# A change to a kernel

A Trainium2 kernel in raw Bass. Each change is traced through the code before it is run; then its result is given, and at the end why.

## The inputs

From the reference program:

~~~python
kernel_name = 'mk_xattn_seq_d1_seqx_r4_2f63df'
_drawn_inputs = setup_inputs
def setup_inputs(seed: int=0):
    np.random.seed(seed)
    _w = jnp.asarray
    def _rec_inputs():
        import jax
        import jax.numpy as jnp
        _rk = jax.random.key(seed)
        x = -0.0003929 + 0.9999 * jax.random.normal(jax.random.fold_in(_rk, 1), (8, 512, 256), jnp.float32)
        _lenS = 512 - jax.random.randint(jax.random.fold_in(_rk, 7), (8,), 0, max(1, 512 // 4) + 1, jnp.int32)
        _lenS2 = 512 - jax.random.randint(jax.random.fold_in(_rk, 8), (8,), 0, max(1, 512 // 4) + 1, jnp.int32)
        _ctx_1024P = jax.random.normal(jax.random.fold_in(_rk, 11), (8, 16, 256), jnp.float32)
        _ctx_1024c = jax.random.dirichlet(jax.random.fold_in(_rk, 511), 0.3 * jnp.ones((16,), jnp.float32), (8, 512))
        _ctx_1024t = jnp.einsum('bsk,bkd->bsd', _ctx_1024c, _ctx_1024P)
        _ctx_1024t = _ctx_1024t * jax.lax.rsqrt(jnp.mean(jnp.square(_ctx_1024t)) + 1e-12) * 0.953939
        ctx_1024 = 0.000227908 + 0.99994 * (_ctx_1024t + 0.3 * jax.random.normal(jax.random.fold_in(_rk, 611), (8, 512, 256), jnp.float32))
        itok_BxS_0_255 = jax.random.randint(jax.random.fold_in(_rk, 12), (8, 512), 0, 64, jnp.int32)
        return (x, ctx_1024, itok_BxS_0_255)
    x, ctx_1024, itok_BxS_0_255 = _rec_inputs()
    def _L0_xattn_setup():
        import jax, jax.numpy as jnp
        import numpy as np
        import math
        EPS_RMS = 1.1920929e-07
        EPS_DEN = 1e-06
        def rmsnorm(x, gamma):
            ms = jnp.mean(x * x, axis=-1, keepdims=True)
            return x * jax.lax.rsqrt(ms + EPS_RMS) * gamma
        key = jax.random.key(seed)
        ks = jax.random.split(key, 8)
        B, T, K, D = (4, 1024, 64, 256)
        x_tokens = jax.random.normal(ks[0], (B, T, D), dtype=jnp.float32)
        ctx = jax.random.normal(ks[1], (B, K, D), dtype=jnp.float32)
        idx = jnp.sort(jax.random.randint(ks[2], (B, T), 0, K), axis=-1)
        s = 1.0 / math.sqrt(D)
        Wq = jax.random.normal(ks[3], (D, D), dtype=jnp.float32) * s
        Wk = jax.random.normal(ks[4], (D, D), dtype=jnp.float32) * s
        Wv = jax.random.normal(ks[5], (D, D), dtype=jnp.float32) * s
        Wo = jax.random.normal(ks[6], (D, D), dtype=jnp.float32) * s
        return {'x_tokens': x_tokens, 'ctx': ctx, 'ctx_index_per_token': idx, 'gamma_q': jnp.ones((D,), jnp.float32), 'gamma_kv': jnp.ones((D,), jnp.float32), 'Wq': Wq, 'Wk': Wk, 'Wv': Wv, 'Wo': Wo}
    _L0_xattn_all = _L0_xattn_setup()
    _L0_xattn_in = {k: v for k, v in _L0_xattn_all.items() if k in ('gamma_q', 'gamma_kv', 'Wq', 'Wk', 'Wv', 'Wo')}
    del _L0_xattn_all
    return {'x': x, 'ctx_1024': ctx_1024, 'itok_BxS_0_255': itok_BxS_0_255, 'L0_xattn_gamma_q': _L0_xattn_in['gamma_q'], 'L0_xattn_gamma_kv': _L0_xattn_in['gamma_kv'], 'L0_xattn_Wq': _L0_xattn_in['Wq'], 'L0_xattn_Wk': _L0_xattn_in['Wk'], 'L0_xattn_Wv': _L0_xattn_in['Wv'], 'L0_xattn_Wo': _L0_xattn_in['Wo']}
def setup_inputs(seed=0):
    import zlib
    import numpy as np
    out = dict(_drawn_inputs(seed))
    spreads = {'L0_xattn_gamma_q': (1.0, 0.2), 'L0_xattn_gamma_kv': (1.0, 0.2)}
    factors = {}
    for name, (base, spread) in spreads.items():
        noise = np.random.default_rng([zlib.crc32(name.encode()), seed]).standard_normal(out[name].shape)
        drawn = base * np.exp(spread * noise) if base else spread * noise
        out[name] = jnp.asarray(drawn.astype(out[name].dtype))
    for name, factor in factors.items():
        out[name] = (out[name] * factor).astype(out[name].dtype)
    return out
~~~

## The kernel

This version passes the check below. Parts that the changes do not touch are left out, as marked.

~~~python
from contextlib import ExitStack
import concourse.bass as bass
from concourse import mybir
F32 = mybir.dt.float32
F32R = mybir.dt.float32r
I32 = mybir.dt.int32
ALU = mybir.AluOpType
ACT = mybir.ActivationFunctionType
AX = mybir.AxisListType
B, S, D, H = 8, 512, 256, 16
HD = D // H
P = 128
KC = D // P
TPB = S // P
NT = B * TPB
NP = NT // 2
WIN = 3
BLK = 64
ROWS = BLK + WIN - 1
NBLK = S // BLK + 2
# ... lines 21 to 24 left out
AHEAD = 2
# ... lines 26 to 39 left out
    for sem, n in waits:
# ... lines 41 to 51 left out
def window_attention(nc, x_rows, x_cols, ctx_rows, ctx_cols, idx_cols, idx_all, gammas, wq, wkv, wo, out):
    with ExitStack() as stack:
        def sb(name, shape, dt=F32):
            return stack.enter_context(nc.sbuf_tensor(name, shape, dt))
        def pb(name, shape):
            return stack.enter_context(nc.psum_tensor(name, shape, F32))
        def sem(name):
            return stack.enter_context(nc.semaphore(name))
        wq_hl = sb("wq_hl", [P, 2, KC, D], F32R)
        wkv_hl = sb("wkv_hl", [P, 2, KC, 2 * D], F32R)
# ... lines 62 to 67 left out
        idx_sb = sb("idx_sb", [P, NT], I32)
# ... lines 69 to 71 left out
        outside = sb("outside", [P, 1])
        path_flag = sb("path_flag", [1, 1], I32)
# ... lines 74 to 88 stand in the diff
        idx_bc = sb("idx_bc", [P, S], I32)
        onehot = sb("onehot", [P, NBLK, P], F32R)
        onehot_near = onehot[:, 0:2 * TPB, :].rearrange("p (u i) t -> p u (i t)", u=2)
        cT = sb("cT", [P, NBLK, KC * ROWS])
        cT_hl = sb("cT_hl", [P, 2, KC, ROWS], F32R)
        c_rows = sb("c_rows", [P, NBLK, D])
        c_sq = sb("c_sq", [ROWS, D])
# ... lines 96 to 102 left out
        c_rms = sb("c_rms", [ROWS, NBLK])
        shift = sb("shift", [P, WIN, P])
        first_rms = sb("first_rms", [P, WIN])
        kv_hi = sb("kv_hi", [ROWS, 2 * D], F32R)
        kv_lo = sb("kv_lo", [ROWS, 2 * D], F32R)
        table = sb("table", [P, NBLK, WIN, 2 * D], F32R)
        x_sq = sb("x_sq", [P, D])
# ... lines 110 to 119 left out
        wv = sb("wv", [P, 2, 2 * WIN * D])
        aT_hl = sb("aT_hl", [P, 2, 2, 2, KC, P], F32R)
# ... lines 122 to 125 left out
        score_tile = by_tile(score)
        w_tile = by_tile(w_sb)
# ... lines 128 to 134 stand in the diff
        first_hl = table[:, B, :, :].rearrange("p j n -> p (j n)").rearrange("p (x j k m) -> p x j k m", x=2, j=WIN, k=KC)
        first_cT = cT[:, 0, :].rearrange("p (k r) -> p k r", k=KC)
        cT_sq = c_rows[:, :, :].rearrange("p u d -> p (u d)")[:, 0:B * KC * ROWS].rearrange(
            "p (u k r) -> p u k r", u=B, k=KC)
        k_ps = pb("k_ps", [P, 2, 512])
        v_ps = pb("v_ps", [P, 2, 512])
        q_ps = pb("q_ps", [P, 512])
        a_ps = pb("a_ps", [P, 512])
        o_ps = pb("o_ps", [P, 512])
# ... lines 144 to 150 stand in the diff
        norm_ps = [bank[0:ROWS, at:at + 2 * B].rearrange("r (n u) -> r n u", n=2) for bank, at in ((q_ps, 256), (a_ps, 256))]
        idx_here = sem("idx_here")
        wkv_here = sem("wkv_here")
        wq_here = sem("wq_here")
        wo_here = sem("wo_here")
        wkv_high = sem("wkv_high")
        wkv_split = sem("wkv_split")
# ... lines 158 to 166 left out
        row_step = sem("row_step")
# ... lines 168 to 171 left out
        ctx_var = sem("ctx_var")
        ctx_root = sem("ctx_root")
        rms_step = sem("rms_step")
        ctx_rms = sem("ctx_rms")
        cT_high = sem("cT_high")
        cT_split = sem("cT_split")
        kv_ready = sem("kv_ready")
        hi_ready = sem("hi_ready")
        lo_ready = sem("lo_ready")
        table_loaded = sem("table_loaded")
        x_squared = sem("x_squared")
        stored = sem("stored")
        spread_here = sem("spread_here")
# ... lines 185 to 190 stand in the diff
        cT_squared = sem("cT_squared")
        squares_summed = sem("squares_summed")
        shift_ready = sem("shift_ready")
        shifted = sem("shifted")
# ... lines 195 to 202 stand in the diff
        pair_q = sem("pair_q")
        tile_k = sem("tile_k")
# ... lines 205 to 270 left out
        def _(sp):
# ... lines 272 to 276 left out
                sp.dma_start(x_batch[:, b, :, :], x_rows[b]).then_inc(x_loaded, 16)
            sp.dma_start(idx_sb[:, :], idx_all).then_inc(idx_here, 16)
# ... lines 279 to 291 stand in the diff
                         ctx_cols[AHEAD:B, 1].rearrange("b p k r -> p b (k r)")).then_inc(ctx_loaded, 16)
            sp.dma_start(wo_raw[:, :, :], wo).then_inc(wo_here, 16)
            def place_table(u, slot):
                dst = table[:, slot, :, :]
                for j in range(WIN):
                    sp.dma_start(dst[0:BLK, j, :].bitcast(F32), kv_hi[j:j + BLK, :].bitcast(F32)).then_inc(table_loaded, 16)
                sp.wait_ge(lo_ready, u + 1)
                for j in range(WIN):
                    sp.dma_start(dst[BLK:P, j, :].bitcast(F32), kv_lo[j:j + BLK, :].bitcast(F32)).then_inc(table_loaded, 16)
# ... lines 301 to 326 left out
            def other():
# ... lines 328 to 367 left out
                for b in range(B - 2, B):
                    store(b, 0)
                    store(b, 2)
                sp.wait_ge(stored, 16 * 2 * B)
            either(sp, near, other)
        @block.gpsimd
# ... lines 374 to 381 stand in the diff
            for j in range(WIN):
                last = nc.gpsimd.affine_select(out=shift[:, j, :].rearrange("p (h r) -> p h r", h=2),
                                               in_=ones[:, :].rearrange("p (h r) -> p h r", h=2),
                                               compare_op=ALU.is_equal, fill=0.0, base=-j,
                                               pattern=[[0, 2], [-1, BLK]], channel_multiplier=1)
            last.then_inc(shift_ready, 1)
# ... lines 388 to 393 left out
            def near():
# ... lines 395 to 414 left out
                def weigh_last(s):
                    n = WIN * D
                    pool.wait_ge(tile_v_copied, NT)
                    pool.wait_ge(pair_aT, NP - 2)
                    pool.wait_ge(pair_w, NP)
                    nc.gpsimd.tensor_tensor(
                        wv[:, 1, s * n:(s + 1) * n].rearrange("p (a d) -> p a d", d=HD),
                        v_sb[:, 1, s * n:(s + 1) * n].rearrange("p (a d) -> p a d", d=HD),
                        w_sb[:, 1, s * WIN * H:(s + 1) * WIN * H].unsqueeze(2).to_broadcast([P, WIN * H, HD]),
                        ALU.mult).then_inc(last_wv[s], 1)
                def residual(g):
# ... lines 426 to 432 stand in the diff
                split_wo()
                for g in range(NP):
                    if g + 2 < NP:
# ... lines 436 to 443 left out
            def other():
# ... lines 445 to 456 left out
                def body(b):
                    for i in range(TPB):
# ... lines 459 to 470 left out
                        elif not is_first(b) or i == 3:
                            residual(t - 3, (i + 1) % TPB)
                over_batches(pool, body)
# ... lines 474 to 479 stand in the diff
                act.wait_ge(ctx_var, g + 1)
                nc.scalar.activation(c_root[:, slots], c_var[:, slots], ACT.Sqrt).then_inc(ctx_root, 1)
            def wkv_hi(k):
                nc.scalar.activation(wkv_hl[:, 0, k, :], wkv_raw[:, k, :], ACT.Copy,
                                     scale=gkv_sb[:, k:k + 1]).then_inc(wkv_high, 1)
            def wq_hi():
                act.wait_ge(wq_here, 16)
                for k in range(KC):
                    last = nc.scalar.activation(wq_hl[:, 0, k, :], wq_raw[:, k, :], ACT.Copy, scale=gq_sb[:, k:k + 1])
                last.then_inc(wq_high, 1)
            def near():
                def context_high(u):
                    if u >= 2:
                        act.wait_ge(kv_ready, u)
                    nc.scalar.activation(cT_hl[:, 0, :, :].rearrange("p k r -> p (k r)"), cT[:, u, :],
                                         ACT.Copy).then_inc(cT_high, 1)
                def context_root_square(g, slots):
                    act.wait_ge(rms_step, 4 * g + 1)
                    nc.scalar.activation(norm_ps[g][:, 0, 0:slots.stop - slots.start], c_r0[:, slots],
                                         ACT.Square).then_inc(rms_step, 1)
                def kv_high(u):
                    act.wait_ge(kv_ready, u + 1)
                    act.wait_ge(ctx_rms, 1 if u < AHEAD else 2)
                    if u >= 2:
                        act.wait_ge(table_loaded, (u - 1) * 32 * WIN)
                    nc.scalar.activation(kv_hi[:, :], kv_ps[0:ROWS, :], ACT.Copy,
                                         scale=c_rms[:, u:u + 1]).then_inc(hi_ready, 1)
                def first_columns_high(j):
                    act.wait_ge(ctx_first, 16)
# ... lines 509 to 520 stand in the diff
                        act.wait_ge(q_done, g - 1)
                    nc.scalar.activation(xT_hl[:, g % 2, 0].rearrange("p s k t -> p (s k t)"),
                                         xT[:, g % 2].rearrange("p s k t -> p (s k t)"), ACT.Copy).then_inc(cols_high, 1)
                def make_onehot(b):
                    bank = v_ps[:, 1, :] if b == 0 else kv_ps[:, :]
                    act.wait_ge(spread_done, b + 1)
                    if b >= 2:
                        act.wait_ge(tile_v, TPB * (b - 1))
                    nc.scalar.activation(onehot_near[:, b % 2, :], bank, ACT.Relu, bias=one_less[:, :]).then_inc(onehot_made, 1)
                def query_copy(g):
                    act.wait_ge(q_done, g + 1)
                    if g >= 2:
                        act.wait_ge(tile_prod, 2 * (g - 1))
                    nc.scalar.activation(q_sb[:, g % 2, :], q_ps[:, :], ACT.Copy).then_inc(pair_q, 1)
# ... lines 535 to 564 left out
                def attention_high_last(s):
                    act.wait_ge(last_aT[s], 1)
                    act.wait_ge(pair_o, NP - 2)
                    nc.scalar.activation(aT_hl[:, 1, 0, s].rearrange("p k t -> p (k t)"), v_ps[:, s, 0:D],
                                         ACT.Copy).then_inc(last_ahigh[s], 1)
                def copy_out(g):
# ... lines 571 to 573 left out
                    nc.scalar.activation(o_sb[:, g % 2, :], o_ps[:, :], ACT.Copy).then_inc(pair_copied, 1)
                for j in range(WIN):
# ... lines 576 to 618 stand in the diff
                copy_out(NP - 2)
                attention_high_last(1)
            def other():
# ... lines 622 to 632 left out
                def kv_high(g, u, slot):
# ... lines 634 to 637 left out
                    nc.scalar.activation(kv_hi[:, :], kv_ps[0:ROWS, :], ACT.Copy,
                                         scale=c_rms[:, slot:slot + 1]).then_inc(hi_ready, 1)
                def columns_high(t, i, loads):
                    act.wait_ge(xT_loaded[i // 2], loads)
                    nc.scalar.activation(xT_hl[:, i // 2, 0, i % 2], xT[:, i // 2, i % 2], ACT.Copy).then_inc(xT_high, 1)
# ... lines 643 to 665 left out
                def body(b):
# ... lines 667 to 672 left out
                    for i in range(TPB):
# ... lines 674 to 690 left out
                        nc.scalar.activation(v_tile[:, i, :], v_win[:, 0:WIN * D], ACT.Copy).then_inc(v_copied, 1)
# ... lines 692 to 697 left out
                    attention_high(t, t, a_bank(t))
# ... lines 699 to 705 stand in the diff
            dve.wait_ge(outside_step, 1)
            nc.vector.tensor_scalar(above[:, :], idx_max[:, :], float(BLK - 1), None, ALU.is_gt).then_inc(outside_step, 1)
            dve.wait_ge(outside_step, 2)
            nc.vector.scalar_tensor_tensor(outside[:, :], idx_min[:, :], 0.0, above[:, :], ALU.is_lt,
# ... lines 710 to 720 stand in the diff
            def ctx_variance(g, slots, sums):
                if not is_first(g):
                    dve.wait_ge(ctx_rms, g)
                nc.vector.tensor_scalar(c_var[:, slots], sums, 1.0 / D, EPS_RMS, ALU.mult, ALU.add).then_inc(ctx_var, 1)
            def wkv_low(k):
                dve.wait_ge(wkv_high, k + 1)
                nc.vector.scalar_tensor_tensor(wkv_hl[:, 1, k, :], wkv_raw[:, k, :], gkv_sb[:, k:k + 1],
                                               wkv_hl[:, 0, k, :].bitcast(F32), ALU.mult, ALU.subtract).then_inc(wkv_split, 1)
            def wq_low():
                dve.wait_ge(wq_high, 1)
                for k in range(KC):
                    last = nc.vector.scalar_tensor_tensor(wq_hl[:, 1, k, :], wq_raw[:, k, :], gq_sb[:, k:k + 1],
                                                          wq_hl[:, 0, k, :].bitcast(F32), ALU.mult, ALU.subtract)
                last.then_inc(wq_split, 1)
            def context_low(u, slot):
                dve.wait_ge(cT_high, u)
                nc.vector.tensor_tensor(cT_hl[:, 1, :, :].rearrange("p k r -> p (k r)"), cT[:, slot, :],
                                        cT_hl[:, 0, :, :].rearrange("p k r -> p (k r)").bitcast(F32),
                                        ALU.subtract).then_inc(cT_split, 1)
            def kv_low(u, slot):
                dve.wait_ge(hi_ready, u + 1)
                nc.vector.scalar_tensor_tensor(kv_lo[:, :], kv_ps[0:ROWS, :], c_rms[:, :].unsqueeze(2)[:, slot, :],
                                               kv_hi[:, :].bitcast(F32), ALU.mult, ALU.subtract).then_inc(lo_ready, 1)
            def near():
                def first_columns_low(j):
                    dve.wait_ge(first_cT_high, j + 1)
                    nc.vector.tensor_tensor(
                        first_hl[:, 1, j, :, :].rearrange("p k (h r) -> p k h r", h=2),
# ... lines 749 to 759 stand in the diff
                        dve.wait_ge(ctx_root, g + 1)
                        nc.vector.reciprocal(c_r0[:, slots], c_root[:, slots]).then_inc(rms_step, 1)
                    def near_one():
                        dve.wait_ge(rms_step, 4 * g + 2)
                        nc.vector.tensor_tensor(c_vr[:, slots], square_of, c_var[:, slots], ALU.mult).then_inc(rms_step, 1)
                    def correction():
                        dve.wait_ge(rms_step, 4 * g + 3)
                        nc.vector.tensor_scalar(fix, c_vr[:, slots], -0.5, 1.5, ALU.mult, ALU.add).then_inc(rms_step, 1)
                    def corrected():
                        dve.wait_ge(rms_step, 4 * g + 4)
# ... lines 770 to 787 stand in the diff
                                            AX.X, ALU.add).then_inc(summed, 1)
                def bound(g):
                    dve.wait_ge(summed, g + 1)
                    dve.wait_ge(x_squared, 2 * g + 2)
                    nc.vector.scalar_tensor_tensor(den_max[:, :, :], x_ss[:, g % 2, :].unsqueeze(2).to_broadcast([P, 2, H]),
                                                   DEN_LEAST, den_ps, ALU.add, ALU.max).then_inc(bounded, 1)
# ... lines 794 to 804 left out
                def product(g, s):
                    dve.wait_ge(pair_q, g + 1)
                    dve.wait_ge(tile_k, 2 * g + s + 1)
                    if g >= 1 and s == 0:
                        dve.wait_ge(scored, g)
                    nc.vector.tensor_tensor(
                        prod[:, s, :].rearrange("p (j d) -> p j d", j=WIN),
                        k_win[:, 0:WIN * D].rearrange("p (j d) -> p j d", j=WIN),
                        q_sb[:, g % 2, s * D:(s + 1) * D].unsqueeze(1).to_broadcast([P, WIN, D]),
                        ALU.mult).then_inc(tile_prod, 1)
# ... lines 815 to 829 left out
                def weigh_last(s):
                    n = WIN * D
                    dve.wait_ge(tile_v_copied, NT - 1)
                    dve.wait_ge(pair_aT, NP - 2)
                    dve.wait_ge(pair_w, NP)
                    nc.vector.tensor_tensor(
                        wv[:, 1, s * n:(s + 1) * n].rearrange("p (a d) -> p a d", d=HD),
                        v_sb[:, 1, s * n:(s + 1) * n].rearrange("p (a d) -> p a d", d=HD),
                        w_sb[:, 1, s * WIN * H:(s + 1) * WIN * H].unsqueeze(2).to_broadcast([P, WIN * H, HD]),
                        ALU.mult).then_inc(last_wv[s], 1)
                def residual_last(s):
# ... lines 841 to 885 stand in the diff
                normalize(NP - 1)
                weigh_last(0)
                attention_low(NP - 2)
# ... lines 889 to 892 left out
            def other():
                def ctx_norms(g, slots):
# ... lines 895 to 1006 left out
        def _(pe):
# ... lines 1008 to 1012 left out
            def project(to, columns, weights_hl, which=range(len(PARTS))):
                for n in which:
                    x, y = PARTS[n]
                    for k in range(KC):
                        last = nc.tensor.matmul(to, columns[:, x, k, :], weights_hl[:, y, k, :],
                                                start=(n == 0 and k == 0), stop=(n == len(PARTS) - 1 and k == KC - 1))
                return last
            def near():
                def sum_squares(first, end, group, bank, n):
                    pe.wait_ge(cT_squared, group + 1)
                    for u in range(first, end):
                        for k in range(KC):
# ... lines 1025 to 1048 stand in the diff
                    if u >= 2:
                        pe.wait_ge(onehot_made, max(u - 1, 2))
                    project(kv_ps[0:ROWS, :], cT_hl, wkv_hl).then_inc(kv_ready, 1)
                def query(g):
                    pe.wait_ge(cols_split, g + 1)
                    if g >= 1:
                        pe.wait_ge(pair_q, g)
                    if g >= 2:
                        pe.wait_ge(pair_w, g - 1)
                    for s in range(2):
                        last = project(q_ps[:, s * D:(s + 1) * D], xT_hl[:, g % 2, :, s], wq_hl)
                    last.then_inc(q_done, 1)
                def gather(b, i, to, at, done):
                    for j in range(WIN):
                        last = nc.tensor.matmul(to[:, j * D:(j + 1) * D], onehot_near[:, b % 2, i * P:(i + 1) * P],
                                                table[:, b, j, at:at + D], start=True, stop=True)
                    last.then_inc(done, 1)
                def keys(g, s):
                    t = 2 * g + s
                    b, i = t // TPB, t % TPB
# ... lines 1069 to 1075 stand in the diff
                        pe.wait_ge(tile_prod, t)
                    gather(b, i, k_win, 0, tile_k)
                def values(g, s):
                    t = 2 * g + s
                    if t > 0:
                        pe.wait_ge(tile_v_copied, t)
                    gather(t // TPB, t % TPB, v_win, D, tile_v)
                def transpose_tile(to, slot, s):
                    at = s * WIN * D
                    for k in range(KC):
                        for j in range(WIN):
                            last = nc.tensor.matmul(to[:, k * P:(k + 1) * P],
                                                    wv[:, slot, at + j * D + k * P:at + j * D + (k + 1) * P],
                                                    ident[:, :], start=(j == 0), stop=(j == WIN - 1), is_transpose=True)
                    return last
                def transpose_sum(g):
                    pe.wait_ge(pair_wv, g + 1)
                    if g == 0:
                        pe.wait_ge(ctx_var, 2)
                    else:
                        pe.wait_ge(pair_asplit, g)
                    for s in range(2):
                        last = transpose_tile(a_ps[:, s * D:(s + 1) * D], g % 2, s)
                    last.then_inc(pair_aT, 1)
                def project_out(g):
# ... lines 1101 to 1103 left out
                    for s in range(2):
                        last = project(o_ps[:, s * D:(s + 1) * D], aT_hl[:, g % 2, :, s], wo_hl)
# ... lines 1106 to 1133 stand in the diff
                        transpose_sum(g - 2)
                    keys(g, 1)
                    values(g, 1)
                    if g % 2 == 1 and g // 2 + 1 < B:
                        spread(g // 2 + 1)
                    if g + 1 < NP:
# ... lines 1140 to 1226 left out
    wq, wk, wv, wo = (np.asarray(w) for w in (L0_xattn_Wq, L0_xattn_Wk, L0_xattn_Wv, L0_xattn_Wo))
# ... lines 1228 to 1232 left out
    idx_cols = idx.reshape(B, P, TPB).transpose(0, 2, 1).reshape(B, S)
# ... lines 1234 to 1249 left out
~~~

## The check

Each version is built for the chip and then run in the instruction-level simulator with its race detector on. The run must end, and the outputs must be finite and agree with the reference within bounds. A version can fail by a data race, a semaphore race, a deadlock, NaN or inf, wrong values, a read of memory that it has not written, or a refusal by the build. The simulator fills memory that was never written with NaN and refuses most reads of bytes that still belong to an earlier tile.

## Change 1, to the kernel above

~~~diff
--- before.py
+++ after.py
@@ -74,15 +74,17 @@
         row_i32 = sb("row_i32", [P, 1], I32)
         row_and = sb("row_and", [P, 1], I32)
         row_of = sb("row_of", [P, 1])
-        odd_i32 = sb("odd_i32", [P, 1], I32)
-        odd_of = sb("odd_of", [P, 1])
+        group_i32 = sb("group_i32", [P, 1], I32)
+        group_of = sb("group_of", [P, 1])
         slope = sb("slope", [P, 1])
         offset = sb("offset", [P, 1])
         minus_row = sb("minus_row", [P, 1])
         one_less = sb("one_less", [P, 1])
-        col_i32 = sb("col_i32", [P, P], I32)
-        spread_st = sb("spread_st", [P, P], F32R)
-        spread_mv = sb("spread_mv", [P, 2, S], F32R)
+        col_i32 = sb("col_i32", [P, BLK], I32)
+        batch_i32 = sb("batch_i32", [P, B], I32)
+        batch_is = sb("batch_is", [P, B])
+        spread_st = sb("spread_st", [P, B, P], F32R)
+        spread_mv = sb("spread_mv", [P, S], F32R)
         x_sb = sb("x_sb", [P, NT, D])
         xT = sb("xT", [P, 2, 2, KC, P])
         xT_hl = sb("xT_hl", [P, 2, 2, 2, KC, P], F32R)
@@ -128,7 +130,8 @@
         v_tile = by_tile(v_sb)
         wv_tile = by_tile(wv)
         o_tile = by_tile(o_sb)
-        spread_i32 = wv[:, 0, 0:2 * S].rearrange("p (h t) -> p h t", h=2).bitcast(I32)
+        spread_row = x_sq[:, 0:P]
+        spread_i32 = wv[:, 0, 0:S].bitcast(I32)
         wo_raw = wv[:, 1, 0:KC * D].rearrange("p (k n) -> p k n", k=KC)
         wq_raw = v_tile[:, TPB - 1, 0:KC * D].rearrange("p (k n) -> p k n", k=KC)
         wkv_raw = o_sb[:, :, :].rearrange("p t d -> p (t d)").rearrange("p (k n) -> p k n", k=KC)
@@ -144,7 +147,9 @@
         kv_ps = pb("kv_ps", [P, 512])
         k_win = k_ps[:, :, :].rearrange("p a b -> p (a b)")
         v_win = v_ps[:, :, :].rearrange("p a b -> p (a b)")
-        first_banks = (a_ps, o_ps, kv_ps)
+        first_keys = (a_ps[:, 0:D], o_ps[:, 0:D], kv_ps[:, 0:D])
+        first_values = (v_ps[:, 0, 0:D], v_ps[:, 1, 0:D], a_ps[:, D:2 * D])
+        shifted_ps = q_ps[:, 384:384 + WIN]
         rect_ps = q_ps[:, 0:2 * WIN * H]
         den_ps = q_ps[:, 128:128 + 2 * H].rearrange("p (t h) -> p t h", t=2)
         inv_ps = q_ps[:, 192:192 + 2 * H].rearrange("p (t h) -> p t h", t=2)
@@ -185,6 +190,7 @@
         col_ready = sem("col_ready")
         spread_zero = sem("spread_zero")
         spread_step = sem("spread_step")
+        spread_st_ready = sem("spread_st_ready")
         spread_ready = sem("spread_ready")
         spread_done = sem("spread_done")
         onehot_made = sem("onehot_made")
@@ -195,8 +201,11 @@
         first_rms_ready = sem("first_rms_ready")
         first_cT_high = sem("first_cT_high")
         first_cT_split = sem("first_cT_split")
-        first_ready = sem("first_ready")
-        first_high = sem("first_high")
+        first_k_ready = sem("first_k_ready")
+        first_k_high = sem("first_k_high")
+        first_k_low = sem("first_k_low")
+        first_v_ready = sem("first_v_ready")
+        first_v_high = sem("first_v_high")
         cols_high = sem("cols_high")
         cols_split = sem("cols_split")
         q_done = sem("q_done")
@@ -279,13 +288,9 @@
             sp.dma_start(cT[:, 0:AHEAD, :],
                          ctx_cols[0:AHEAD, 1].rearrange("b p k r -> p b (k r)")).then_inc(ctx_first, 16)
             sp.dma_start(gamma_sb[:, :, :], gammas).then_inc(wkv_here, 16)
-            sp.dma_start(wkv_raw[:, :, :], wkv).then_inc(wkv_here, 16)
+            for n in range(2):
+                sp.dma_start(spread_i32[32 * n:32 * n + B, :], idx_cols).then_inc(spread_here, 16)
             load_columns(0)
-            sp.dma_start(wq_raw[:, :, :], wq).then_inc(wq_here, 16)
-            sp.wait_ge(spread_zero, 1)
-            for n in range(2):
-                sp.dma_start(spread_i32[n:P:32, :, :],
-                             idx_cols.rearrange("(h q) s -> q h s", h=2)).then_inc(spread_here, 16)
             load_rows(0)
             load_columns(1)
             sp.dma_start(cT[:, AHEAD:B, :],
@@ -374,8 +379,8 @@
         def _(pool):
             nc.gpsimd.memset(ones[:, :], 1.0).then_inc(ones_ready, 1)
             nc.gpsimd.iota(row_i32[:, :], pattern=[[0, 1]], base=0, channel_multiplier=1).then_inc(row_step, 1)
-            nc.gpsimd.iota(col_i32[:, :].rearrange("p (u r) -> p u r", u=2), pattern=[[0, 2], [1, BLK]], base=0,
-                           channel_multiplier=0).then_inc(col_ready, 1)
+            nc.gpsimd.iota(col_i32[:, :], pattern=[[1, BLK]], base=0, channel_multiplier=0).then_inc(col_ready, 1)
+            nc.gpsimd.iota(batch_i32[:, :], pattern=[[-1, B]], base=P, channel_multiplier=1).then_inc(col_ready, 1)
             pool.wait_ge(ones_ready, 1)
             nc.gpsimd.affine_select(out=ident[:, :], in_=ones[:, :], compare_op=ALU.is_equal, fill=0.0, base=0,
                                     pattern=[[-1, P]], channel_multiplier=1).then_inc(ident_ready, 1)
@@ -426,7 +431,19 @@
                     pool.wait_ge(pair_copied, g + 1)
                     rows = x_sb[:, 2 * g:2 * g + 2, :].rearrange("p i d -> p (i d)")
                     nc.gpsimd.tensor_tensor(rows, o_sb[:, g % 2, :], rows, ALU.add).then_inc(pair_res, 1)
+                def spread_rows():
+                    pool.wait_ge(cT_squared, 1)
+                    pool.wait_ge(spread_here, 32)
+                    pool.wait_ge(spread_zero, 1)
+                    nc.gpsimd.tensor_copy(spread_mv[0:B, :], spread_i32[0:B, :]).then_inc(spread_ready, 1)
+                    pool.wait_ge(spread_ready, 1)
+                    nc.gpsimd.tensor_copy(spread_mv[32:32 + B, :], spread_i32[32:32 + B, :]).then_inc(spread_ready, 1)
+                    pool.wait_ge(spread_ready, 2)
+                    nc.gpsimd.tensor_tensor(spread_mv[0:B, :], spread_mv[0:B, :].bitcast(F32), spread_mv[0:B, :].bitcast(F32),
+                                            ALU.mult).then_inc(spread_ready, 1)
+                    pool.wait_ge(spread_ready, 3)
                 square_context(0, AHEAD, ctx_first)
+                spread_rows()
                 columns_low(0)
                 square_context(AHEAD, B, ctx_loaded)
                 columns_low(1)
@@ -474,6 +491,8 @@
             either(pool, near, other)
         @block.scalar
         def _(act):
+            act.dma_start(wkv_raw[:, :, :], wkv).then_inc(wkv_here, 16)
+            act.dma_start(wq_raw[:, :, :], wq).then_inc(wq_here, 16)
             act.wait_ge(ones_ready, 1)
             nc.scalar.activation(c_root[0:1, 0:1], ones[0:1, 0:1], ACT.Sqrt)
             def ctx_sqrt(g, slots):
@@ -509,12 +528,16 @@
                     nc.scalar.activation(first_hl[:, 0, j, :, :].rearrange("p k (h r) -> p k h r", h=2),
                                          first_cT[:, :, j:j + BLK].unsqueeze(2).to_broadcast([P, KC, 2, BLK]),
                                          ACT.Copy).then_inc(first_cT_high, 1)
-                def first_table_high(j):
-                    act.wait_ge(*((kv_ready, 1) if j == WIN - 1 else (first_ready, j + 1)))
+                def first_keys_high(j):
+                    act.wait_ge(first_k_ready, j + 1)
                     act.wait_ge(first_rms_ready, 1)
-                    nc.scalar.activation(table[:, 0, j, :], first_banks[j][:, :], ACT.Copy,
+                    nc.scalar.activation(table[:, 0, j, 0:D], first_keys[j], ACT.Copy,
+                                         scale=first_rms[:, j:j + 1]).then_inc(first_k_high, 1)
+                def first_values_high(j):
+                    act.wait_ge(*((kv_ready, 1) if j == WIN - 1 else (first_v_ready, j + 1)))
+                    nc.scalar.activation(table[:, 0, j, D:2 * D], first_values[j], ACT.Copy,
                                          scale=first_rms[:, j:j + 1]).then_inc(
-                        hi_ready if j == WIN - 1 else first_high, 1)
+                        hi_ready if j == WIN - 1 else first_v_high, 1)
                 def columns_high(g):
                     act.wait_ge(xT_loaded[g % 2], 16 * (g // 2 + 1))
                     if g >= 2:
@@ -576,43 +599,47 @@
                     first_columns_high(j)
                 act.wait_ge(wkv_here, 32)
                 wkv_hi(0)
+                wkv_hi(1)
+                columns_high(0)
                 ctx_sqrt(0, slice(0, AHEAD))
                 context_root_square(0, slice(0, AHEAD))
-                wkv_hi(1)
-                columns_high(0)
-                context_high(1)
-                first_table_high(0)
                 wq_hi()
                 act.wait_ge(spread_step, 4)
                 make_onehot(0)
-                first_table_high(1)
-                first_table_high(2)
+                for j in range(WIN):
+                    first_keys_high(j)
+                columns_high(1)
+                context_high(1)
                 query_copy(0)
-                columns_high(1)
+                for j in range(WIN):
+                    first_values_high(j)
                 for g in range(NP):
                     if g >= 3:
                         copy_out(g - 3)
                     if g + 2 < NP:
                         columns_high(g + 2)
+                    if g == 0:
+                        query_copy(1)
                     values_copy(g, 0)
                     square_tokens(g, 0)
                     if g >= 2:
                         attention_high(g - 2)
                     values_copy(g, 1)
-                    if g == 0:
-                        ctx_sqrt(1, slice(AHEAD, B))
-                        context_root_square(1, slice(AHEAD, B))
                     if g % 2 == 1 and g // 2 + 1 < B:
                         make_onehot(g // 2 + 1)
-                    if g + 1 < NP:
+                    if g + 1 < NP and g > 0:
                         query_copy(g + 1)
                     square_tokens(g, 1)
+                    if g == 1:
+                        context_root_square(1, slice(AHEAD, B))
                     u = made_in(g)
                     if u is not None:
                         kv_high(u)
                         if u + 1 < B:
                             context_high(u + 1)
                     rectify(g)
+                    if g == 0:
+                        ctx_sqrt(1, slice(AHEAD, B))
                 copy_out(NP - 3)
                 attention_high(NP - 2)
                 attention_high_last(0)
@@ -699,7 +726,7 @@
             either(act, near, other)
         @block.vector
         def _(dve):
-            nc.vector.memset(spread_i32[:, :, :], 0).then_inc(spread_zero, 1)
+            nc.vector.memset(spread_mv[:, :].bitcast(F32), 0.0).then_inc(spread_zero, 1)
             dve.wait_ge(idx_here, 16)
             nc.vector.tensor_reduce(idx_max[:, :], idx_sb[:, :], AX.X, ALU.max)
             nc.vector.tensor_reduce(idx_min[:, :], idx_sb[:, :], AX.X, ALU.min).then_inc(outside_step, 1)
@@ -710,11 +737,11 @@
                                            ALU.max).then_inc(outside_step, 1)
             dve.wait_ge(row_step, 1)
             nc.vector.tensor_scalar(row_and[:, :], row_i32[:, :], BLK - 1, None, ALU.bitwise_and)
-            nc.vector.tensor_scalar(odd_i32[:, :], row_i32[:, :], 1, None, ALU.bitwise_and).then_inc(row_step, 1)
+            nc.vector.tensor_scalar(group_i32[:, :], row_i32[:, :], 5, None, ALU.logical_shift_right).then_inc(row_step, 1)
             dve.wait_ge(row_step, 2)
             nc.vector.tensor_copy(row_of[:, :], row_and[:, :])
             nc.vector.tensor_scalar(minus_row[:, :], row_and[:, :], -1.0, None, ALU.mult)
-            nc.vector.tensor_copy(odd_of[:, :], odd_i32[:, :]).then_inc(row_step, 1)
+            nc.vector.tensor_copy(group_of[:, :], group_i32[:, :]).then_inc(row_step, 1)
             dve.wait_ge(outside_summed, 1)
             nc.vector.tensor_copy(path_flag[0:1, 0:1], q_ps[0:1, 0:1]).then_inc(flag_ready, 1)
             dve.wait_ge(row_step, 3)
@@ -749,11 +776,16 @@
                         first_cT[:, :, j:j + BLK].unsqueeze(2).to_broadcast([P, KC, 2, BLK]),
                         first_hl[:, 0, j, :, :].rearrange("p k (h r) -> p k h r", h=2).bitcast(F32),
                         ALU.subtract).then_inc(first_cT_split, 1)
-                def first_table_low(j):
-                    dve.wait_ge(*((hi_ready, 1) if j == WIN - 1 else (first_high, j + 1)))
+                def first_keys_low(j):
+                    dve.wait_ge(first_k_high, j + 1)
+                    nc.vector.scalar_tensor_tensor(
+                        table[BLK:P, 0, j, 0:D], first_keys[j][BLK:P, :], first_rms[BLK:P, j:j + 1],
+                        table[BLK:P, 0, j, 0:D].bitcast(F32), ALU.mult, ALU.subtract).then_inc(first_k_low, 1)
+                def first_values_low(j):
+                    dve.wait_ge(*((hi_ready, 1) if j == WIN - 1 else (first_v_high, j + 1)))
                     return nc.vector.scalar_tensor_tensor(
-                        table[BLK:P, 0, j, :], first_banks[j][BLK:P, :], first_rms[BLK:P, j:j + 1],
-                        table[BLK:P, 0, j, :].bitcast(F32), ALU.mult, ALU.subtract)
+                        table[BLK:P, 0, j, D:2 * D], first_values[j][BLK:P, :], first_rms[BLK:P, j:j + 1],
+                        table[BLK:P, 0, j, D:2 * D].bitcast(F32), ALU.mult, ALU.subtract)
                 def ctx_norms(g, slots):
                     square_of, fix = (norm_ps[g][:, n, 0:slots.stop - slots.start] for n in range(2))
                     def guess():
@@ -770,18 +802,22 @@
                         nc.vector.tensor_tensor(c_rms[:, slots], c_r0[:, slots], fix, ALU.mult).then_inc(ctx_rms, 1)
                     return guess, near_one, correction, corrected
                 def spread_constants():
-                    nc.vector.tensor_scalar(slope[:, :], odd_of[:, :], 4.0, -2.0, ALU.mult, ALU.add).then_inc(spread_step, 1)
-                    nc.vector.tensor_scalar(offset[:, :], odd_of[:, :], 1.0, -1.0, ALU.mult, ALU.add).then_inc(spread_step, 1)
-                    dve.wait_ge(spread_step, 2)
-                    dve.wait_ge(col_ready, 1)
-                    nc.vector.tensor_scalar(spread_st[:, :], col_i32[:, :], slope[:, :], offset[:, :], ALU.mult,
-                                            ALU.add).then_inc(spread_step, 1)
+                    nc.vector.tensor_scalar(slope[:, :], group_of[:, :], 2.0, None, ALU.mult).then_inc(spread_step, 1)
+                    nc.vector.tensor_scalar(offset[:, :], group_of[:, :], 1.0, -1.0, ALU.mult, ALU.add).then_inc(spread_step, 1)
+                    dve.wait_ge(col_ready, 2)
+                    nc.vector.tensor_scalar(batch_i32[:, :], batch_i32[:, :], 31, None, ALU.bitwise_and).then_inc(spread_step, 1)
                     nc.vector.scalar_tensor_tensor(one_less[:, :], row_of[:, :], minus_row[:, :], ones[:, 0:1], ALU.mult,
                                                    ALU.add).then_inc(spread_step, 1)
-                def spread_rows(h):
-                    dve.wait_ge(spread_here, 32)
-                    nc.vector.scalar_tensor_tensor(spread_mv[:, h, :], spread_i32[:, h, :], odd_of[:, :], spread_i32[:, h, :],
-                                                   ALU.add, ALU.mult).then_inc(spread_ready, 1)
+                    dve.wait_ge(spread_step, 4)
+                    nc.vector.tensor_scalar(batch_is[:, :], batch_i32[:, :], 0.0, None, ALU.is_equal).then_inc(spread_step, 1)
+                    for u in range(2):
+                        last = nc.vector.tensor_scalar(spread_row[:, u * BLK:(u + 1) * BLK], col_i32[:, :], slope[:, :],
+                                                       offset[:, :], ALU.mult, ALU.add)
+                    last.then_inc(spread_step, 1)
+                    dve.wait_ge(spread_step, 6)
+                    nc.vector.tensor_tensor(spread_st[:, :, :], spread_row[:, :].unsqueeze(1).to_broadcast([P, B, P]),
+                                            batch_is[:, :].unsqueeze(2).to_broadcast([P, B, P]),
+                                            ALU.mult).then_inc(spread_st_ready, 1)
                 def sums(g):
                     dve.wait_ge(squared, g + 1)
                     nc.vector.tensor_reduce(den_ps, w_raw[:, :].rearrange("p (t j h) -> p t h j", t=2, j=WIN),
@@ -841,45 +877,57 @@
                     t = NT - 2 + s
                     dve.wait_ge(last_o[s], 1)
                     nc.vector.tensor_tensor(x_sb[:, t, :], k_ps[:, s, 0:D], x_sb[:, t, :], ALU.add).then_inc(last_res[s], 1)
+                spread_constants()
                 for j in range(WIN):
                     first_columns_low(j)
-                spread_constants()
+                wkv_low(0)
                 dve.wait_ge(squares_summed, 1)
                 ctx_variance(0, slice(0, AHEAD), k_win[0:ROWS, 0:AHEAD * P].rearrange("r (u n) -> r u n", n=P)[:, :, 0])
-                wkv_low(0)
+                wkv_low(1)
                 for step in ctx_norms(0, slice(0, AHEAD)):
                     step()
-                wkv_low(1)
+                wq_low()
                 dve.wait_ge(shifted, 1)
-                nc.vector.tensor_copy(first_rms[:, :], v_win[:, 0:WIN]).then_inc(first_rms_ready, 1)
-                spread_rows(0)
+                nc.vector.tensor_copy(first_rms[:, :], shifted_ps).then_inc(first_rms_ready, 1)
+                for j in range(WIN):
+                    first_keys_low(j)
                 context_low(1, 1)
-                first_table_low(0)
-                wq_low()
-                first_table_low(1)
-                first_table_low(2).then_inc(lo_ready, 1)
+                def context_step(u):
+                    kv_low(u, u)
+                    if u + 1 < B:
+                        context_low(u + 1, u + 1)
+                product(0, 0)
                 for g in range(NP):
-                    product(g, 0)
+                    if g > 2:
+                        product(g, 0)
                     if g >= 1:
+                        if g <= 2:
+                            context_step(g)
                         sums(g - 1)
                         bound(g - 1)
                         invert(g - 1)
                         normalize(g - 1)
                     product(g, 1)
                     if g == 0:
-                        dve.wait_ge(squares_summed, 2)
-                        ctx_variance(1, slice(AHEAD, B), a_ps[0:ROWS, AHEAD:B])
-                        spread_rows(1)
-                        for step in ctx_norms(1, slice(AHEAD, B)):
+                        for j in range(WIN):
+                            last = first_values_low(j)
+                        last.then_inc(lo_ready, 1)
+                    if g == 1:
+                        for step in ctx_norms(1, slice(AHEAD, B))[1:]:
                             step()
                     if g >= 2:
                         attention_low(g - 2)
                     reduce(g)
                     u = made_in(g)
-                    if u is not None:
-                        kv_low(u, u)
-                        if u + 1 < B:
-                            context_low(u + 1, u + 1)
+                    if g == 0:
+                        dve.wait_ge(squares_summed, 2)
+                        ctx_variance(1, slice(AHEAD, B), a_ps[0:ROWS, AHEAD:B])
+                        product(1, 0)
+                        ctx_norms(1, slice(AHEAD, B))[0]()
+                    elif g == 1:
+                        product(2, 0)
+                    elif u is not None:
+                        context_step(u)
                 sums(NP - 1)
                 bound(NP - 1)
                 invert(NP - 1)
@@ -1025,24 +1073,22 @@
                             last = nc.tensor.matmul(bank[0:ROWS, u * n:(u + 1) * n], cT_sq[:, u, k, :], ones[:, 0:n],
                                                     start=(k == 0), stop=(k == KC - 1))
                     last.then_inc(squares_summed, 1)
-                def first_products(j, which):
+                def first_products(to, j, at, which):
                     for n in which:
                         x, y = PARTS[n]
                         for k in range(KC):
-                            last = nc.tensor.matmul(first_banks[j][:, :], first_hl[:, x, j, k, :], wkv_hl[:, y, k, :],
+                            last = nc.tensor.matmul(to, first_hl[:, x, j, k, :], wkv_hl[:, y, k, at:at + D],
                                                     start=(n == 0 and k == 0),
                                                     stop=(n == len(PARTS) - 1 and k == KC - 1))
                     return last
                 def spread(b):
-                    h, q = b // 4, b % 4
-                    pe.wait_ge(spread_ready, h + 1)
                     if b == 0:
-                        pe.wait_ge(spread_step, 3)
+                        pe.wait_ge(spread_ready, 3)
+                        pe.wait_ge(spread_st_ready, 1)
                     else:
                         pe.wait_ge(lo_ready, 2 if b == 1 else min(b + 2, B))
                     bank = v_ps[:, 1, :] if b == 0 else kv_ps[:, :]
-                    nc.tensor.matmul(bank, spread_st[32 * q:32 * q + 2, :], spread_mv[32 * q:32 * q + 2, h, :],
-                                     start=True, stop=True).then_inc(spread_done, 1)
+                    nc.tensor.matmul(bank, spread_st[:, b, :], spread_mv[:, :], start=True, stop=True).then_inc(spread_done, 1)
                 def kv_project(u):
                     pe.wait_ge(cT_split, u)
                     pe.wait_ge(lo_ready, u)
@@ -1069,7 +1115,7 @@
                     if i == 0:
                         pe.wait_ge(onehot_made, b + 1)
                         if b == 0:
-                            pe.wait_ge(lo_ready, 1)
+                            pe.wait_ge(first_k_low, WIN)
                         else:
                             pe.wait_ge(table_loaded, 32 * WIN * b)
                     if t > 0:
@@ -1106,28 +1152,37 @@
                     last.then_inc(pair_o, 1)
                 sum_squares(0, AHEAD, 0, k_win, P)
                 pe.wait_ge(wkv_high, KC)
-                for j in range(2):
+                for j in range(WIN):
                     pe.wait_ge(first_cT_split, j + 1)
-                    first_products(j, [0, 1])
+                    first_products(first_keys[j], j, 0, [0, 1])
+                spread(0)
+                pe.wait_ge(wkv_split, KC)
+                for j in range(WIN):
+                    first_products(first_keys[j], j, 0, [2]).then_inc(first_k_ready, 1)
                 pe.wait_ge(ctx_rms, 1)
                 pe.wait_ge(shift_ready, 1)
                 for j in range(WIN):
-                    last = nc.tensor.matmul(v_win[:, j:j + 1], shift[0:ROWS, j, :], c_rms[:, 0:1], start=True, stop=True)
+                    last = nc.tensor.matmul(shifted_ps[:, j:j + 1], shift[0:ROWS, j, :], c_rms[:, 0:1], start=True, stop=True)
                 last.then_inc(shifted, 1)
-                pe.wait_ge(wkv_split, KC)
-                for j in range(2):
-                    first_products(j, [2]).then_inc(first_ready, 1)
-                pe.wait_ge(first_cT_split, WIN)
-                first_products(2, [0, 1, 2]).then_inc(kv_ready, 1)
-                spread(0)
+                first_products(first_values[0], 0, D, [0, 1, 2]).then_inc(first_v_ready, 1)
+                pe.wait_ge(first_rms_ready, 1)
                 pe.wait_ge(wq_split, 1)
                 query(0)
+                keys(0, 0)
+                pe.wait_ge(onehot_made, 1)
+                first_products(first_values[1], 1, D, [0, 1, 2]).then_inc(first_v_ready, 1)
+                first_products(first_values[2], 2, D, [0, 1, 2]).then_inc(kv_ready, 1)
+                keys(0, 1)
+                query(1)
+                sum_squares(AHEAD, B, 1, a_ps, 1)
+                pe.wait_ge(lo_ready, 1)
+                values(0, 0)
+                kv_project(1)
+                values(0, 1)
                 pe.wait_ge(ident_ready, 1)
-                for g in range(NP):
+                for g in range(1, NP):
                     keys(g, 0)
                     values(g, 0)
-                    if g == 0:
-                        sum_squares(AHEAD, B, 1, a_ps, 1)
                     if g == 2:
                         pe.wait_ge(wo_split, 1)
                     if g >= 2:
~~~

### Trace

1. Hunks in order.
- SBUF: `group_*` replaces `odd_*`; `col_i32` [P,64]; `batch_i32`, `batch_is`; `spread_st` [P,8,128]; `spread_mv` [P,512]. Net per partition: +3584 −2048 −256 +64 = +1344 bytes.
- Views: `spread_row` over `x_sq`, and a smaller `spread_i32` in `wv` slot 0.
- PSUM: `first_keys` in `a_ps`, `o_ps`, `kv_ps` columns 0:256; `first_values` in `v_ps` banks 0 and 1 and in `a_ps[:, 256:512]`; `shifted_ps` in `q_ps` 384:387.
- Semaphores: `spread_st_ready`, `first_k_*`, `first_v_*`.
- Sync and Act: index loads go to partitions 0:8 and 32:40; the `wkv` and `wq` loads move to the Act queue.
- Pool: `batch_i32` iota, `spread_rows`.
- Act: keys and values highs are split; `ctx_sqrt(1)` moves to the end of g=0 and `context_root_square(1)` into g=1.
- DVE: memset of `spread_mv`; new constants; reordered body; `ctx_norms(1)[1:]` moves into g=1.
- PE: split products; g=0 is unrolled, with `sum_squares(1)` ahead of the `lo_ready` wait.

2. Do the spread constants still give the right one-hot? Group 0 has slope 0 and offset −1, so its product is −idx². Group 1 has slope 2 and offset 0, giving 2·col·idx. `one_less` is 1−row², so the bank plus bias is 1−(idx−row)², and Relu leaves 1 only on a match. `batch_i32` is (128+p−b)&31, zero at p = b, 32+b, 64+b and 96+b. The last two groups multiply rows of `spread_mv` that the memset made zero. The values are right.

3. Are those bytes written before PE reads them? Pool waits `spread_zero` 1 and `spread_here` 32, copies both row groups, and squares rows 0:8 after `spread_ready` 2. PE waits `spread_ready` 3 and `spread_st_ready` 1. On DVE, `spread_step` counts slope 1, offset 2, batch 3, `one_less` 4, then 5 and 6, with waits at 4 and 6. Act's wait of 4 still covers `one_less`. `x_sq` is free: `square_tokens(0, 0)` follows `make_onehot(0)`, which waits on the spread that needed `spread_st`.

4. Loads: `wkv_here` reaches 32 from gammas (Sync) and `wkv` (Act), one increment of 16 each, and Act waits 32, meaning both. `wq_here` has one DMA and a wait of 16. Both close.

5. First products on PE. Key groups [0, 1] open in `a_ps`, `o_ps` and `kv_ps`; `spread(0)` then goes to `v_ps` bank 1; group [2] closes each key. No other `start=True` touches those three banks between, so no accumulation bit is lost. `shifted_ps` is written after `ctx_rms` 1, when `norm_ps[0]` in `q_ps` is finished with. `query(0)` overwrites that bank only after `first_rms_ready`.

6. `keys(0, 0)` waits `onehot_made` 1 and `first_k_low` 3, so the key halves of table slot 0 are complete, and no reader of `first_keys` remains. Then `first_values[1]` takes `v_ps` bank 1, already read by `make_onehot(0)`, and `first_values[2]` takes `a_ps[:, 256:512]` and raises `kv_ready` to 1.

7. Next on PE: `keys(0, 1)`, `query(1)`, `sum_squares(AHEAD, B, 1, a_ps, 1)`, and only then `pe.wait_ge(lo_ready, 1)`. The sum writes `a_ps[0:66, 2:8]`. Question: have the readers of `a_ps[:, 256:512]` finished? They are `first_values_high(2)` on Act and `first_values_low(2)` on DVE.

8. PE's waits before that sum: `tile_prod` 1 is `product(0, 0)`, ahead of the lows on DVE. `pair_q` 1 is `query_copy(0)`, ahead of the highs on Act. `cols_split` 2 follows `columns_high(1)`, also ahead of them. `cT_squared` 2 comes from Pool's `square_context`, which waits on `ctx_loaded`. None requires the value highs or lows. `lo_ready` 1 would, but it stands after the sum. In the old order `values(0, 0)` preceded the sum, and `keys(0, 0)` had waited `lo_ready` 1.

9. Can they overlap in time? DVE reaches the value lows only after `product(0, 1)`, which needs `tile_k` 2 from `keys(0, 1)`. In that span PE runs only the `query(1)` matmuls before the sum. So the reads and writes lie close together with nothing ordering them. The bytes differ, but the bank and quadrants 0 to 2 are shared. The Trainium skill's PSUM page states that TensorE writing a bank and quadrant while ScalarE or VectorE reads it is a collision even at disjoint columns. This is a bank conflict.

10. Second user of `a_ps`: `norm_ps[1]` at columns 256:272, rows 0:66. Act's `context_root_square(1)` writes it in g=1, and DVE's `near_one`, `correction` and `corrected` use it in g=1 after `product(1, 1)`. PE's `transpose_sum(0)` overwrites columns 256:512 at g=2. Its waits are `pair_wv` 1 and `ctx_var` 2. Formerly all norm steps ran in DVE's g=0, before `normalize(0)` could raise `pair_w`. Now `normalize(0)` precedes them, so a weighing of pair 0 no longer implies that they ran.

11. Other printed waits on the way to that transpose: `keys(2, 0)` is t=4, b=1, needing `tile_prod` 4 (`product(1, 1)`, just ahead of the norm steps), `onehot_made` 2 (Act's `make_onehot(1)`, ahead of the root square) and `table_loaded` 96. Table slot 1 needs only `kv_high(1)`, with `ctx_rms` 1. `values(2, 0)` needs `tile_v_copied` 4, Act's `values_copy(1, 1)`, also earlier. Nothing printed demands `ctx_rms` 2 or `rms_step` 8. The bodies of the weighing and `split_wo` are left out, so this byte-level overlap rests on printed waits alone. It is a second ordering fault of the same kind.

12. Deadlock? DVE at the end of g=0 waits `squares_summed` 2, which PE raises without needing `lo_ready`. `product(1, 0)` needs `query_copy(1)`, placed in Act's g=0 after `q_done` 2, and `tile_k` 3 from `keys(1, 0)` after `tile_prod` 2. `ctx_sqrt(1)` needs `ctx_var` 2, issued before `product(1, 0)`. `near_one` needs `rms_step` 6 from Act after `query_copy(2)`, whose `query(2)` needs `pair_w` 1 from the earlier `normalize(0)`. No cycle appears. The total SBUF size cannot be formed from the printed lines, and the growth is small.

13. Weighing: the arithmetic, counts and new buffers hold. The fault met first is `sum_squares(1)` writing bank `a_ps` with no wait for the Act and DVE reads of `first_values[2]`. The later `norm_ps[1]` against `transpose_sum(0)` overlap points the same way. The forecast is a race report on `a_ps`.

Verdict before the run: it fails with a data race (chance of passing: 12 in 100).

### Result

The version failed with a data race.

~~~text
PsumBankConflict: PSUM bank conflict (core 0): Activation READ(a_ps) and the earlier PE WRITE(a_ps) both use PSUM bank 5, partitions 0-31, and nothing orders them: the earlier instruction is PE instruction #81 and engine Activation is only synchronized with PE instructions through #64.
Prior Instruction I-3735 :  PE Matmult out=[dt.float32@a_ps_set+2:[[512, 66], [1, 1]]] in=[dt.float32@ones_set:[[128, 128], [1, 1]], dt.float32@c_rows_set+330:[[2560, 128], [1, 66]]] start_tensor_calc=False stop_tensor_calc=True tile_size=(128, 128) tile_position=(0, 0) 
Current Instruction I-1187 : ACT Activation wait:S[kv_ready]>=1 out=[dt.float32r@table_set+1280:[[15360, 128], [1, 256]]] in=[dt.float32@a_ps_set+256:[[512, 128], [1, 256]], 0, dt.float32@first_rms_set+2:[[3, 128], [1, 1]], 0] func=ActivationFunctionType.Copy  update:S[hi_ready]++1
~~~

## Trying a fix

Steps 7 to 9 found this: I-3735 is `sum_squares` at u=2, k=1, and I-1187 is `first_values_high(2)`. PE needs `lo_ready` 1 before that sum. Steps 10 and 11 expose the sibling: `transpose_sum(0)` needs `ctx_rms` 2, since `ctx_var` 2 precedes `norm_ps[1]`'s use.

~~~diff
--- before.py
+++ after.py
@@ -1138,5 +1138,5 @@
                     pe.wait_ge(pair_wv, g + 1)
                     if g == 0:
-                        pe.wait_ge(ctx_var, 2)
+                        pe.wait_ge(ctx_rms, 2)
                     else:
                         pe.wait_ge(pair_asplit, g)
@@ -1175,6 +1175,6 @@
                 keys(0, 1)
                 query(1)
+                pe.wait_ge(lo_ready, 1)
                 sum_squares(AHEAD, B, 1, a_ps, 1)
-                pe.wait_ge(lo_ready, 1)
                 values(0, 0)
                 kv_project(1)
~~~

`lo_ready` 1 follows both reads of `first_values[2]` and needs only `keys(0, 1)` from PE, which is already issued. `ctx_rms` 2 follows Act's root square and DVE's last read of `norm_ps[1]`, and through `ctx_root` also the read behind `ctx_var` 2. Those steps need PE's `query(2)` in g=1, ahead of the transpose, so no cycle appears. No count or buffer changes. The left-out waits, above all around `made_in`, remain the risk, and a later hidden fault is possible. Chance of passing: 82 in 100.

The patched version passed the check.

The run confirms that the patched order passes the check, not on a chip; the `ctx_rms` hunk was not tested alone, so it is unproven by itself. The patch cures the reported fault: the sum now waits for the value reads. Its other hunk makes `transpose_sum(0)` wait for the norm steps of group 1. A `lo_ready` wait inside `sum_squares` for group 1 would serve too. "needs only `keys(0, 1)`" is false: `lo_ready` 1 also needs `first_v_ready` 2 and `kv_ready` 1 from the three value products, likewise already issued. That `query(2)` is issued in g=1 rests on left-out lines; the patched run ended, so no deadlock arose in it.

## Why change 1 failed

The rule comes from the message: two engines using one PSUM bank and quadrant must be ordered, even at different bytes. Before the change, `keys(0, 0)` waited `lo_ready` 1 ahead of the sum.

A chip would be harmed if the accesses met in time: the Trainium skill's PSUM page reports wrong reads and an error even at disjoint columns.

The trace in hindsight. The trace's verdict was right, for the reported cause. Steps 7 to 9 decided it, and they hold. Recounted: +1344 bytes, `tile_prod` 4, `rms_step` 6 and `table_loaded` 96 all hold. Steps 10 and 11 named a second overlap, resting partly on left-out lines, as step 11 says; the patched version waits `ctx_rms` 2 there, so it does not have it. Step 11's "Table slot 1 needs only `kv_high(1)`" is false: `table_loaded` 96 also counts the copies of `kv_lo`, which wait `lo_ready` 2 from `kv_low(1)`. That runs in DVE's `context_step(1)`, ahead of the norm steps, so the step's conclusion stands. The failing run stopped at the first conflict and does not test it (not run alone). The patched version keeps the spread constants, split loads and reordered body, so those doubts of steps 2 to 6 and 12 are settled for the simulator.

To carry over. When a PE write to a shared PSUM bank moves earlier, list every Act and DVE read or write of any column of that bank and quadrant. PE must wait on each earlier one before the write, not after it, directly or through other waits; each later one must wait on the write.
